# A change to a kernel

A Trainium2 kernel in raw Bass. Each change is traced through the code before it is run; then its result is given, and at the end why.

## The inputs

From the reference program:

~~~python
kernel_name = 'mk_lm_tower_d2_tok_ids512_r4_a0b03f'
~~~

The reference program's inputs, by name, type and shape:

~~~text
x: int32 [4, 512]
itok_BS_0_4999: int32 [4, 512]
fside_BS_numeric_value: float32 [4, 512]
mask_BS_i1_0: int32 [4, 512]
L0_tok_event_table: float32 [5000, 128]
L0_tok_value_table: float32 [1250, 128]
L0_tok_w1: float32 [1, 64]
L0_tok_b1: float32 [64]
L0_tok_w2: float32 [64, 128]
L0_tok_b2: float32 [128]
L0_attn_Wq: float32 [128, 128]
L0_attn_bq: float32 [128]
L0_attn_Wk: float32 [128, 128]
L0_attn_bk: float32 [128]
L0_attn_Wv: float32 [128, 128]
L0_attn_bv: float32 [128]
L0_attn_Wo: float32 [128, 128]
L0_attn_bo: float32 [128]
L0_ffn_Wq: float32 [128, 1024]
L0_ffn_bq: float32 [1024]
L0_ffn_keys: float32 [8, 2, 64, 64]
L0_ffn_w_down: float32 [4096, 128]
L0_ffn_w_up: float32 [4096, 128]
L1_attn_w_q: float32 [128, 512]
L1_attn_w_k: float32 [128, 512]
L1_attn_w_v: float32 [128, 512]
L1_attn_w_out: float32 [512, 128]
L1_attn_b_out: float32 [128]
L1_ffn_gate_weight: float32 [128, 16]
L1_ffn_w1: float32 [16, 128, 128]
L1_ffn_b1: float32 [16, 128]
L1_ffn_w2: float32 [16, 128, 128]
L1_ffn_b2: float32 [16, 128]
~~~

## The kernel

This version passes the check below. Parts that the changes do not touch are left out, as marked.

~~~python
import concourse.bass as bass
from concourse import mybir
from contextlib import ExitStack
def tower(nc, x_idx, val_idx, num_rows, mask_idx, event_table, value_table, tok_w1, tok_b1, tok_w2b2,
          a0_wqkv, a0_bqkv, a0_wo, a0_bo, pk_wqT, pk_bq, pk_keys, pk_down, pk_up,
          a1_wq, a1_wk, a1_wv, a1_wo, a1_bo, moe_gate, moe_w1, moe_b1, moe_w2, moe_b2, out):
    F32, BF16, F32R = mybir.dt.float32, mybir.dt.bfloat16, mybir.dt.float32r
    I32, U32 = mybir.dt.int32, mybir.dt.uint32
    ALU, ACT, AX = mybir.AluOpType, mybir.ActivationFunctionType, mybir.AxisListType
    ds = bass.ds
    P = 128
    B, S, D = 4, 512, 128
    TPB = S // P
    NT = B * TPB
    EPS = 1e-5
    HD = tok_w1.shape[0]
    H = 8
    UNITS = H * TPB
    DH0 = D // H
    AUG = 32
    HPG = P // AUG
    DH1 = 64
    NK, TOP = 64, 8
    HK = H * TOP
    NU, NV = 128, 32
    HALF = P // 2
    GT = 16
    GP = HALF // GT
    IG = 4
    NE, CAP = 16, S // 16 * 2
    EP = 32
    EMB = (0, 4, 5, 6)
    GATED = 9
    with ExitStack() as ctx:
        def sb(name, shape, dt=F32):
            return ctx.enter_context(nc.sbuf_tensor(name, shape, dt))
        def sem(name):
            return ctx.enter_context(nc.semaphore(name))
        bank = [ctx.enter_context(nc.psum_tensor(f"bank{i}", [P, 512], F32))[:, :] for i in range(2)]
        quad = ctx.enter_context(nc.psum_tensor("quad", [P, 4, 512], F32))
        bank += [quad[:, i, :] for i in range(4)]
        bank += [ctx.enter_context(nc.psum_tensor(f"bank{i}", [P, 512], F32))[:, :] for i in (6, 7)]
        h = sb("h", [P, NT * D])
        ident = sb("ident", [P, P])
        ones = sb("ones", [P, P])
        mhalf = sb("mhalf", [P, TPB * H])
        phalf = sb("phalf", [P, TPB * H])
        def h_tile(t):
            return h[:, ds(t * D, D)]
# ... lines 50 to 54 left out
        xnT = sb("xnT", [P, S])
# ... lines 56 to 69 left out
        class Scope:
            def __init__(self):
                self.stack = ExitStack()
            def sb(self, name, shape, dt=F32):
                return self.stack.enter_context(nc.sbuf_tensor(name, shape, dt))
            def close(self):
                self.stack.close()
        class AttentionMemory:
            def __init__(self, n, sc, k_parts):
                self.qT = sc.sb(n + "_qT", [P, H, S], F32R)
                self.kT = sc.sb(n + "_kT", [P, k_parts, H, S], F32R)
                self.v = sc.sb(n + "_v", [P, TPB, H, P], F32R)
                self.eT = sc.sb(n + "_eT", [P, 2, 2, TPB, S], F32R)
                self.e = sc.sb(n + "_e", [P, 3, S])
                self.en = sc.sb(n + "_en", [P, 3, S])
                self.negmax = sc.sb(n + "_negmax", [P, 4])
                self.rowsum = sc.sb(n + "_rowsum", [P, 4])
                self.rrec = sc.sb(n + "_rrec", [P, 4])
# ... lines 88 to 110 left out
        sC = Scope()
        relu_in = sC.sb("relu_in", [P, NV, P])
        vals_t = sC.sb("vals", [P, NV * P])
        vals = vals_t[:].rearrange("p (v t) -> p v t", v=NV)
        one_u_t = sC.sb("one_u", [P, NU, HALF], BF16)
        iota_u_t = sC.sb("iota_u", [P, NU, HALF], BF16)
        one_u, iota_u = one_u_t[:], iota_u_t[:]
        one_v = sC.sb("one_v", [P, NV, HALF], BF16)
        w_v = sC.sb("w_v", [P, 3, NV, HALF], BF16)
        iota8 = sC.sb("iota8", [P, 1, TOP])
        wqT_s = vals_t[:, 0:1024].rearrange("p (h d) -> p h d", h=H)
        keys_s = vals_t[:, 1024:2048].rearrange("p (h n) -> p h n", h=H)
        bqb_s = vals_t[:, 2048:3072].rearrange("p (h t) -> p h t", h=H)
        keyw = sC.sb("keyw", [P, H * P])
        keyb = sC.sb("keyb", [P, H * P])
        sc = sC.sb("sc", [P, H, 2, NK])
        m8 = sC.sb("m8", [P, H, 2, TOP])
        i8 = sC.sb("i8", [P, H, 2, TOP], U32)
        i8f = sC.sb("i8f", [P, H, TOP])
        g_sb = sC.sb("g_sb", [P, 2, GT * NV])
# ... lines 131 to 142 left out
        pT = sC.sb("pT", [P, HALF])
        pres = sC.sb("pres", [P, 2, HALF])
        psp = sC.sb("psp", [P, 3, HALF], BF16)
# ... lines 146 to 172 left out
        consts, v_zero = sem("consts_ready"), sem("v0_cleared")
# ... lines 174 to 179 left out
            def __init__(self, n):
                self.var = sem(n + "_var_ready")
                self.rstd = sem(n + "_rstd_ready")
                self.xn = sem(n + "_xn_ready")
                self.ps = sem(n + "_xnT_in_psum")
                self.sb = sem(n + "_xnT_in_sbuf")
# ... lines 186 to 207 left out
        augT_ps, augT_act, augT_dve = sem("augT_in_psum"), sem("augT_by_act"), sem("augT_by_dve")
        p1_ps, p1_hi, p1_lo = sem("proj1_in_psum"), sem("proj1_hi"), sem("proj1_lo")
        bq_b, kw_ps, kw_sb = sem("bq_spread"), sem("keyw_in_psum"), sem("keyw_in_sbuf")
        sc_ps, sc_raw, sc_sb, best, pexp, uvp_rdy = sem("scores_in_psum"), sem("scores_copied"), sem("scores_ready"), sem("best_ready"), sem("pexp"), sem("uvp_ready")
        uvpT_ps, uvpT_sb, onehot = sem("uvpT_in_psum"), sem("uvpT_in_sbuf"), sem("onehot_ready")
        g_cp, vals_pool = sem("g_copied"), sem("vals_by_pool")
        i8f_rdy = sem("second_index_as_float")
        place_rdy, ext_rdy, psp_rdy, third_w = sem("second_place_one_hot"), sem("second_index_picked"), sem("weight_parts_ready"), sem("third_weight_part")
        g_ps, vals_rdy, in_ps, relu_rdy = sem("g_in_psum"), sem("vals_ready"), sem("inner_in_psum"), sem("relu_ready")
        ffn_ps, ffn_add = sem("ffn_in_psum"), sem("ffn_added")
        lg_ps, lg_sb, lg_exp_in, lg_exp, aff_rdy = sem("gate_in_psum"), sem("gate_max"), sem("gate_exp_in"), sem("gate_exp"), sem("aff_ready")
# ... lines 219 to 224 left out
        def _(sp):
# ... lines 226 to 243 left out
            sp.dma_start(wu_t[:], pk_up).then_inc(ld_exp, 16)
            sp.wait_ge(a0.add, B)
            sp.dma_start(vals_t[:, 0:1024], pk_wqT).then_inc(ld_pk, 16)
            sp.dma_start(vals_t[:, 1024:2048], pk_keys).then_inc(ld_pk, 16)
# ... lines 248 to 261 left out
        def _(pool):
# ... lines 263 to 267 left out
            nc.gpsimd.affine_select(out=ident[:], in_=ident[:], compare_op=ALU.not_equal, fill=1.0, base=0,
                                    pattern=[[-1, P]], channel_multiplier=1).then_inc(consts, 1)
            def gather(b):
                for t in range(b * TPB, (b + 1) * TPB):
                    for rows, idx, table in ((ev_rows, idx_e, event_table), (vv_rows, idx_v, value_table)):
                        nc.gpsimd.indirect_dma_start(
                            out=rows[:, t * D:(t + 1) * D], out_offset=None, in_=table,
                            in_offset=bass.IndirectOffsetOnAxis(ap=idx[:, t:t + 1].bitcast(U32), axis=0)).then_inc(gath[b], 16)
            pool.wait_ge(ld_idx, 32)
            gather(0)
            gather(1)
            def rstd_step(ln, i, n):
                pool.wait_ge(ln.var, i + 1)
                nc.gpsimd.tensor_tensor(rstd[:, 0:n], veps[:, 0:n], mhalf[:, 0:n], ALU.pow).then_inc(ln.rstd, 1)
            def normalise(a, b):
                m = a.mem
                for s in range(UNITS):
                    pool.wait_ge(a.rc, b * UNITS + s + 1)
                    if s >= 3:
                        pool.wait_ge(a.tr, b * UNITS + s - 2)
                    nc.gpsimd.tensor_tensor(m.en[:, s % 3, :], m.e[:, s % 3, :],
                                            m.rrec[:, s % 4:s % 4 + 1].to_broadcast([P, S]),
                                            ALU.mult).then_inc(a.nr, 1)
            def powers0(b):
                rstd_step(lnB, b, TPB)
                if isinstance(b, int) and b == 0:
                    gather(2)
                    gather(3)
                pool.wait_ge(sig2, b + 1)
                nc.gpsimd.tensor_tensor(st0[:, 2], st0[:, 1], phalf[:].rearrange("p (j h) -> p j h", j=TPB),
                                        ALU.pow).then_inc(sigma, 1)
# ... lines 299 to 302 left out
            normalise(a0, B - 1)
            pool.wait_ge(a0.add, B)
            nc.gpsimd.iota(iota_u, [[1, NU], [0, HALF]], base=0, channel_multiplier=0,
                           allow_small_or_imprecise_dtypes=True).then_inc(consts, 1)
            nc.gpsimd.iota(iota8[:], [[0, 1], [1, TOP]], base=0, channel_multiplier=0,
                           allow_small_or_imprecise_dtypes=True).then_inc(consts, 1)
            def scores_bias(t):
                for q in range(2):
                    pool.wait_ge(sc_raw, t * 2 + q + 1)
                    part = sc[:, 4 * q:4 * q + 4].rearrange("p h a n -> p (h a n)")
                    nc.gpsimd.tensor_tensor(part, part, keyb[:, q * 512:(q + 1) * 512], ALU.add).then_inc(sc_sb, 1)
            def pick_second(t):
                pool.wait_ge(i8f_rdy, t + 1)
                pool.wait_ge(place_rdy, t + 1)
                nc.gpsimd.tensor_tensor(ext[:, 1].rearrange("p (h k) a -> p h k a", h=H),
                                        ext[:, 1].rearrange("p (h k) a -> p h k a", h=H),
                                        i8f[:].unsqueeze(2).to_broadcast([P, H, TOP, TOP]),
                                        ALU.mult).then_inc(ext_rdy, 1)
            def third_part(t):
                pool.wait_ge(psp_rdy, t + 1)
                for n in range(2):
                    tok = slice(n * HALF // 2, (n + 1) * HALF // 2)
                    nc.gpsimd.tensor_tensor(w_v[:, 2, :, tok], one_v[:, :, tok],
                                            psp[:, 2, tok].unsqueeze(1).to_broadcast([P, NV, HALF // 2]),
                                            ALU.mult).then_inc(third_w, 1)
            def weigh_second(t):
                for c in range(GP):
                    pool.wait_ge(g_cp, t * GP + c + 1)
                    span = slice(HALF + c * GT, HALF + (c + 1) * GT)
                    nc.gpsimd.tensor_tensor(vals[:, :, span], relu_in[:, :, span],
                                            g_sb[:, c % 2, :].rearrange("p (t v) -> p v t", v=NV),
                                            ALU.mult).then_inc(vals_pool, 1)
            rstd_step(lnC, 0, 1)
            scores_bias(0)
            pick_second(0)
            rstd_step(lnC, 1, 1)
            third_part(0)
            scores_bias(1)
            with pool.Fori(0, NT - 2) as t:
                weigh_second(t)
                pick_second(t + 1)
                rstd_step(lnC, t + 2, 1)
                third_part(t + 1)
                scores_bias(t + 2)
            weigh_second(NT - 2)
            pick_second(NT - 1)
            third_part(NT - 1)
            weigh_second(NT - 1)
            rstd_step(lnD, 0, TPB)
            with pool.Fori(0, B - 1) as b:
# ... lines 353 to 358 left out
        def _(act):
            def copy_xnT(ln, i, n=S, src=None, dst=None):
                act.wait_ge(ln.ps, i + 1)
                nc.scalar.copy(xnT[:, 0:n] if dst is None else dst,
                               bank[7][:, 0:n]).then_inc(ln.sb, 1)
            def attention(a, b, next_ln=None):
                m = a.mem
                def exp(s):
                    act.wait_ge(a.mx, b * UNITS + s + 1)
                    if s >= 3:
                        act.wait_ge(a.nr, b * UNITS + s - 2)
                    nc.scalar.activation(m.e[:, s % 3, :], bank[s % 2][:, :], ACT.Exp,
                                         bias=m.negmax[:, s % 4:s % 4 + 1],
                                         accum_out=m.rowsum[:, s % 4:s % 4 + 1]).then_inc(a.ex, 1)
                def expT_hi(s):
                    hd, j = s // TPB, s % TPB
                    act.wait_ge(a.tr, b * UNITS + s + 1)
                    if j == 0 and hd >= 2:
                        act.wait_ge(a.pv, b * UNITS + TPB * (hd - 1))
                    nc.scalar.copy(m.eT[:, hd % 2, 0, :, j * P:(j + 1) * P],
                                   bank[2 + s % 2].rearrange("p (c n) -> p c n", c=TPB)).then_inc(a.hi, 1)
                def outT(g):
                    act.wait_ge(a.pv, b * UNITS + TPB * a.group * (g + 1))
                    nc.scalar.copy(a.oT[:, g, :], bank[4 + g % 2]).then_inc(a.ots, 1)
                for s in range(UNITS + 9):
                    if s < UNITS:
                        exp(s)
                    if 0 <= s - 3 < UNITS:
                        expT_hi(s - 3)
                    done = s - 8
                    if done > 0 and done % (TPB * a.group) == 0:
                        outT(done // (TPB * a.group) - 1)
                    if s == UNITS + 4 and next_ln is not None:
                        copy_xnT(next_ln, b + 1)
# ... lines 393 to 396 left out
            def heads0(b):
                act.wait_ge(qkv_sb, b * TPB + TPB)
                nc.scalar.square(k2, k4).then_inc(squares, 1)
                nc.scalar.copy(ka[:, :, :, 0:DH0], k4)
                act.wait_ge(dev_rdy, b + 1)
                nc.scalar.square(dev2, dev).then_inc(squares, 1)
                nc.scalar.square(q2, q4).then_inc(squares, 1)
                act.drain()
                act.wait_ge(k_aug_rdy, b + 1)
                nc.scalar.copy(k_st[:, :, :, 0, :].bitcast(F32R), k_aug[:].unsqueeze(2).to_broadcast([P, TPB * H, 2, AUG])).then_inc(st_hi, 1)
                act.wait_ge(v_zero, 1)
                for a in range(HPG):
                    last = nc.scalar.copy(mB.v[:, :, a:H:HPG, a * AUG:a * AUG + DH0],
                                          qkv0[:, :, 2 * D:].rearrange("p j (g a d) -> p j g a d", a=HPG, d=DH0)[:, :, :, a, :])
                last.then_inc(v0_hi, 1)
                for n in range(H):
                    act.wait_ge(augT_ps, b * 2 * H + n + 1)
                    nc.scalar.copy(mB.kT[:, 0, n, :], bank[n % 4][:, :]).then_inc(augT_act, 1)
                    if n == 3:
                        act.wait_ge(nf, b + 1)
                        nc.scalar.activation(st0[:, 6], st0[:, 5], ACT.Exp, scale=-1.0).then_inc(enf, 1)
                act.wait_ge(aug, b + 1)
                nc.scalar.copy(q_st[:, :, 0:2, :].bitcast(F32R), q_aug[:].unsqueeze(2).to_broadcast([P, TPB * H, 2, AUG])).then_inc(st_hi, 1)
                for n in range(0, H, 2):
                    act.wait_ge(augT_ps, b * 2 * H + H + n + 1)
                    nc.scalar.copy(mB.qT[:, n, :], bank[n % 4][:, :]).then_inc(augT_act, 1)
            copy_xnT(lnB, 0)
            heads0(0)
            with act.Fori(0, B - 1) as b:
                attention(a0, b, lnB)
                heads0(b + 1)
            attention(a0, B - 1)
            for n, (dst, src) in enumerate(((keyw, 0), (keyw, 1), (keyb, 2), (keyb, 3))):
                act.wait_ge(kw_ps, n + 1)
                nc.scalar.copy(dst[:, (src % 2) * 512:(src % 2) * 512 + 512], bank[src][:, :]).then_inc(kw_sb, 1)
            def relu_inner(t):
                if not (isinstance(t, int) and t == 0):
                    act.wait_ge(vals_rdy, t * GP)
                    act.wait_ge(vals_pool, t * GP)
                for g in range(NV // IG):
                    act.wait_ge(in_ps, t * (NV // IG) + g + 1)
                    nc.scalar.activation(relu_in[:, IG * g:IG * g + IG, :],
                                         bank[g % 2][:, :].rearrange("p (v t) -> p v t", v=IG),
                                         ACT.Relu).then_inc(relu_rdy, 1)
            def softmax_exp(t):
                act.wait_ge(best, t + 1)
                nc.scalar.activation(pe_[:], pe_[:], ACT.Exp).then_inc(pexp, 1)
            def copy_xnT_tile(t):
                if not (isinstance(t, int) and t == 0):
                    act.wait_ge(in_ps, t * (NV // IG))
                copy_xnT(lnC, t, P)
            def copy_uvpT(t):
                act.wait_ge(uvpT_ps, t + 1)
                for dst, c in ((uT, 1), (vT, 2), (pT, 3)):
                    for q in range(2):
                        last = nc.scalar.copy(dst[q * HALF:(q + 1) * HALF, :],
                                              bank[7][q * HALF:(q + 1) * HALF,
                                                      c * P + q * HALF:c * P + (q + 1) * HALF])
                last.then_inc(uvpT_sb, 1)
            def copy_scores(t):
                if not (isinstance(t, int) and t == 0):
                    act.wait_ge(best, t)
                for q in range(2):
                    act.wait_ge(sc_ps, t * 2 + q + 1)
                    nc.scalar.copy(sc[:, 4 * q:4 * q + 4].rearrange("p h a n -> p (h a n)"),
                                   bank[q][:, :]).then_inc(sc_raw, 1)
            def second_index(t):
                act.wait_ge(best, t + 1)
                if not (isinstance(t, int) and t == 0):
                    act.wait_ge(ext_rdy, t)
                nc.scalar.copy(i8f[:], i8[:, :, 1, :]).then_inc(i8f_rdy, 1)
            def copy_weights(t):
                for c in range(GP):
                    act.wait_ge(g_ps, t * GP + c + 1)
                    if c >= 2:
                        act.wait_ge(vals_pool, t * GP + c - 1)
                    nc.scalar.copy(g_sb[:, c % 2, :], quad[:, 2 * (c % 2) + 1, :]).then_inc(g_cp, 1)
            copy_xnT_tile(0)
            copy_scores(0)
            relu_inner(0)
# ... lines 477 to 495 left out
            def heads1(b):
                for n in range(2 * H + TPB):
                    act.wait_ge(p1_ps, b * (2 * H + TPB) + n + 1)
                    src = bank[n % 4][:, :]
                    if n < H:
                        nc.scalar.mul(mD.qT[:, n, :], src, a1.scale).then_inc(p1_hi, 1)
                    elif n < 2 * H:
                        nc.scalar.copy(mD.kT[:, 0, n - H, :], src).then_inc(p1_hi, 1)
                    else:
                        nc.scalar.copy(mD.v[:, n - 2 * H, :, 0:DH1],
                                       src.rearrange("p (h d) -> p h d", h=H)).then_inc(p1_hi, 1)
            copy_xnT(lnD, 0)
            heads1(0)
# ... lines 509 to 512 left out
            for b in range(B):
                act.wait_ge(lnE.ps, b + 1)
                nc.scalar.copy(xnT[:], bank[7][:, :])
                nc.scalar.copy(xnT_all[:, b * S:(b + 1) * S], bank[7][:, :]).then_inc(lnE.sb, 1)
            act.wait_ge(lg_exp_in, 1)
            nc.scalar.activation(logit, logit, ACT.Exp).then_inc(lg_exp, 1)
            def gelu(b, e):
                act.wait_ge(hid_ps, b * NE + e + 1)
                if isinstance(b, int) and b == 0 and e < 2:
                    pass
                else:
                    act.wait_ge(y_ps, b * NE + e - 1)
                nc.scalar.activation(hidT[:, e % 2, :], bank[e % 2][:, :], ACT.Gelu_apprx_tanh,
                                     bias=b1e[:, e:e + 1]).then_inc(hid_sb, 1)
            def keep_y0(e):
                act.wait_ge(y_ps, e + 1)
                nc.scalar.copy(y0[:, e, :], bank[2 + e % 2]).then_inc(y0_sb, 1)
            gelu(0, 0)
            act.wait_ge(affT_ps, 1)
# ... lines 532 to 543 left out
        def _(dve):
            V = nc.vector
            def ln_stats(ln, first, n):
                for j in range(n):
                    V.bn_stats(stats[:, j, :], h_tile(first + j))
                dve.drain()
                for j in range(n):
                    V.bn_aggr(mv[:, j, :], stats[:, j, :])
                dve.drain()
                V.tensor_scalar(veps[:, 0:n], mv[:, 0:n, 1], EPS, None, ALU.add).then_inc(ln.var, 1)
            def ln_scale(ln, i, first, n):
                if ln is lnE and i:
                    dve.wait_ge(ln.ps, i)
                dve.wait_ge(ln.rstd, i + 1)
                for j in range(n):
                    last = V.tensor_scalar(xn[:, j, :], h_tile(first + j), mv[:, j, 0:1], rstd[:, j:j + 1],
                                           ALU.subtract, ALU.mult)
                last.then_inc(ln.xn, 1)
            def layer_norm(ln, i, first, n):
                ln_stats(ln, first, n)
                ln_scale(ln, i, first, n)
            def attention(a, b, next_ln=None):
                m = a.mem
                def rowmax(s):
                    dve.wait_ge(a.qk, b * UNITS + s + 1)
                    V.tensor_reduce(m.negmax[:, s % 4:s % 4 + 1], bank[s % 2][:, :], AX.X, ALU.max,
                                    negate=True).then_inc(a.mx, 1)
                def invert(s):
                    dve.wait_ge(a.ex, b * UNITS + s + 1)
                    if s >= 4:
                        dve.wait_ge(a.nr, b * UNITS + s - 3)
                    V.reciprocal(m.rrec[:, s % 4:s % 4 + 1], m.rowsum[:, s % 4:s % 4 + 1]).then_inc(a.rc, 1)
                def expT_lo(s):
                    hd, j = s // TPB, s % TPB
                    dve.wait_ge(a.hi, b * UNITS + s + 1)
                    part = m.eT[:, hd % 2, :, :, j * P:(j + 1) * P]
                    V.tensor_tensor(part[:, 1], bank[2 + s % 2].rearrange("p (c n) -> p c n", c=TPB),
                                    part[:, 0].bitcast(F32), ALU.subtract).then_inc(a.lo, 1)
                for s in range(UNITS + 4):
                    if s < UNITS:
                        rowmax(s)
                    if 0 <= s - 1 < UNITS:
                        invert(s - 1)
                    if 0 <= s - 4 < UNITS:
                        expT_lo(s - 4)
                    if s == UNITS and next_ln is not None:
                        ln_stats(next_ln, (b + 1) * TPB, TPB)
                    if s == UNITS + 2 and next_ln is not None:
                        ln_scale(next_ln, b + 1, (b + 1) * TPB, TPB)
            def residual(a, b):
                dve.wait_ge(a.proj, b + 1)
                V.tensor_tensor(h[:, ds(b * S, S)], h[:, ds(b * S, S)], bank[6], ALU.add).then_inc(a.add, 1)
# ... lines 596 to 604 left out
            def embed(b):
                span = slice(b * S, (b + 1) * S)
                dve.wait_ge(emb_ps, b + 1)
                V.tensor_tensor(h[:, span].rearrange("p (j d) -> p j d", j=TPB),
                                bank[EMB[b]][:, :].rearrange("p (j d) -> p j d", j=TPB),
                                mask_f[:, b * TPB:(b + 1) * TPB].unsqueeze(2).to_broadcast([P, TPB, D]), ALU.mult)
                dve.wait_ge(gath[b], 16 * 2 * TPB)
                V.tensor_tensor(ev_rows[:, span], ev_rows[:, span], vv_rows[:, span], ALU.add)
                dve.drain()
                V.tensor_tensor(h[:, span], h[:, span], ev_rows[:, span], ALU.add).then_inc(h_ready, 1)
                dve.drain()
            def heads0(b, before=None):
                def wide(s):
                    return st0[:, s].unsqueeze(3).to_broadcast([P, TPB, H, DH0])
# ... lines 619 to 687 left out
            dve.wait_ge(ld_pk, 48)
            V.tensor_copy(bqb_s, bq_s[:].unsqueeze(2).to_broadcast([P, H, P])).then_inc(bq_b, 1)
            def half_max():
                for n in range(2 * H):
                    V.max(m8[:, n // 2, n % 2, :], sc[:, n // 2, n % 2, :])
                dve.drain()
            def half_index(q):
                for n in range(q * H, q * H + H):
                    V.max_index(i8[:, n // 2, n % 2, :], m8[:, n // 2, n % 2, :], sc[:, n // 2, n % 2, :])
            def pair_scores():
                V.tensor_tensor(pair_s[:], m8[:, :, 0, :].unsqueeze(3).to_broadcast([P, H, TOP, TOP]),
                                m8[:, :, 1, :].unsqueeze(2).to_broadcast([P, H, TOP, TOP]), ALU.add)
            def pair_best():
                for n in range(H):
                    V.max(b8[:, n, :], pair_s[:, n].rearrange("p a b -> p (a b)"))
                dve.drain()
                V.tensor_tensor(pe_[:], b8[:], b8[:, :, 0:1].to_broadcast([P, H, TOP]),
                                ALU.subtract).then_inc(best, 1)
                for n in range(H):
                    V.max_index(bi[:, n, :], b8[:, n, :], pair_s[:, n].rearrange("p a b -> p (a b)"))
                dve.drain()
            def expert_numbers(t):
                flat = bi[:].rearrange("p h k -> p (h k)")
                V.tensor_scalar(bab[:, 1], flat, TOP - 1, None, ALU.bitwise_and)
                V.tensor_scalar(bab[:, 0], flat, 3, None, ALU.logical_shift_right)
                dve.wait_ge(pexp, t + 1)
                V.tensor_reduce(pz[:, 0], pe_[:], AX.X, ALU.add)
                dve.drain()
                for s in (1, 0):
                    last = V.tensor_tensor(ext[:, s], bab[:, s].unsqueeze(2).to_broadcast([P, HK, TOP]),
                                           iota8[:].to_broadcast([P, HK, TOP]), ALU.is_equal)
                    if s:
                        last.then_inc(place_rdy, 1)
                V.reciprocal(pz[:, 1], pz[:, 0])
                dve.drain()
# ... lines 723 to 729 left out
                V.tensor_reduce(ij[:, 0], ext[:, 0], AX.X, ALU.add)
                dve.wait_ge(ext_rdy, t + 1)
                V.tensor_reduce(ij[:, 1], ext[:, 1], AX.X, ALU.add)
                dve.drain()
# ... lines 734 to 738 left out
                V.scalar_tensor_tensor(uvp[:, 1], jhi[:].unsqueeze(1).to_broadcast(both), -float(NV),
                                       ij[:, 1:2].to_broadcast(both), ALU.mult, ALU.add).then_inc(uvp_rdy, 1)
            def one_hots(t, meanwhile=None):
                dve.wait_ge(uvpT_sb, t + 1)
                V.tensor_copy(psp[:, 0], pT[:])
                V.tensor_tensor(one_v[:], iota_u[:, 0:NV, :], vT[:].unsqueeze(1).to_broadcast([P, NV, HALF]),
                                ALU.is_equal)
                dve.drain()
                V.tensor_tensor(pres[:, 0], pT[:], psp[:, 0], ALU.subtract)
                V.tensor_tensor(w_v[:, 0], one_v[:], psp[:, 0].unsqueeze(1).to_broadcast([P, NV, HALF]), ALU.mult)
                if meanwhile is not None:
                    meanwhile()
                dve.drain()
                V.tensor_copy(psp[:, 1], pres[:, 0])
                dve.drain()
                V.tensor_tensor(psp[:, 2], pres[:, 0], psp[:, 1], ALU.subtract).then_inc(psp_rdy, 1)
                V.tensor_tensor(w_v[:, 1], one_v[:], psp[:, 1].unsqueeze(1).to_broadcast([P, NV, HALF]), ALU.mult)
                for c in range(GP):
                    tok = slice(c * GT, (c + 1) * GT)
                    V.tensor_tensor(one_u[:, :, tok], iota_u[:, :, tok],
                                    uT[:, tok].unsqueeze(1).to_broadcast([P, NU, GT]),
                                    ALU.is_equal).then_inc(onehot, 1)
            def weigh(t, c):
                dve.wait_ge(g_ps, t * GP + c + 1)
                if c == 0:
                    dve.wait_ge(relu_rdy, (t + 1) * (NV // IG))
                span = slice(c * GT, (c + 1) * GT)
                V.tensor_tensor(vals[:, :, span], relu_in[:, :, span],
                                quad[:, 2 * (c % 2), :].rearrange("p (t v) -> p v t", v=NV),
                                ALU.mult).then_inc(vals_rdy, 1)
            def ffn_residual(t):
                dve.wait_ge(ffn_ps, t + 1)
                V.tensor_tensor(h_tile(t), h_tile(t), bank[6][:, 0:D], ALU.add).then_inc(ffn_add, 1)
            dve.wait_ge(kw_sb, 4)
            dve.wait_ge(consts, 3)
            layer_norm(lnC, 0, 0, 1)
            dve.wait_ge(sc_sb, 2)
            ln_stats(lnC, 1, 1)
            half_max()
# ... lines 778 to 784 left out
            def spread_and_best(t):
                dve.wait_ge(sc_sb, 2 * (t + 2))
                weigh(t, 0)
                half_max()
# ... lines 789 to 809 left out
            def heads1(b, before=None):
                for n in range(2 * H + TPB):
# ... lines 812 to 815 left out
                    if n < H:
                        half = mD.qT[DH1:P, n, :]
                        V.scalar_tensor_tensor(half, src[DH1:P, :], a1.scale, half.bitcast(F32),
                                               ALU.mult, ALU.subtract).then_inc(p1_lo, 1)
                    elif n < 2 * H:
                        V.tensor_tensor(mD.kT[:, 1, n - H, :], src, mD.kT[:, 0, n - H, :].bitcast(F32),
                                        ALU.subtract).then_inc(p1_lo, 1)
                    else:
                        part = mD.v[:, n - 2 * H, :, :]
                        V.tensor_tensor(part[:, :, DH1:P], src.rearrange("p (h d) -> p h d", h=H),
                                        part[:, :, 0:DH1].bitcast(F32), ALU.subtract).then_inc(p1_lo, 1)
            layer_norm(lnD, 0, 0, TPB)
            heads1(0)
# ... lines 829 to 868 left out
            def add_y0(e):
                for j in range(TPB):
                    last = V.scalar_tensor_tensor(h[:, j * D:(j + 1) * D], y0[:, e, j * D:(j + 1) * D],
                                                  gN[:, j * P + e:j * P + e + 1], h[:, j * D:(j + 1) * D],
                                                  ALU.mult, ALU.add)
                return last
# ... lines 875 to 897 left out
        def _(pe):
            mm, tp = nc.tensor.matmul, nc.tensor.transpose
            def transpose_xn(ln, i, n=TPB):
                pe.wait_ge(ln.xn, i + 1)
                for j in range(n):
                    last = tp(bank[7][:, j * P:(j + 1) * P], xn[:, j, :], ident[:])
                last.then_inc(ln.ps, 1)
            def attention(a, b, logits, next_ln=None):
                m = a.mem
                def expT(s):
                    pe.wait_ge(a.nr, b * UNITS + s + 1)
                    if s >= 2:
                        pe.wait_ge(a.lo, b * UNITS + s - 1)
                    for c in range(TPB):
                        last = tp(bank[2 + s % 2][:, c * P:(c + 1) * P], m.en[:, s % 3, c * P:(c + 1) * P], ident[:])
                    last.then_inc(a.tr, 1)
                def pv(s):
                    hd, c = s // TPB, s % TPB
                    g = hd // a.group
                    if c == 0:
                        pe.wait_ge(a.lo, b * UNITS + TPB * (hd + 1))
                    if s % (TPB * a.group) == 0 and g >= 2:
                        pe.wait_ge(a.ots, b * a.groups + g - 1)
                    for part in range(2):
                        last = mm(bank[4 + g % 2], m.v[:, c, hd, :], m.eT[:, hd % 2, part, c, :],
                                  start=(hd % a.group == 0 and c == 0 and part == 0),
                                  stop=(hd % a.group == a.group - 1 and c == TPB - 1 and part == 1))
                    last.then_inc(a.pv, 1)
                for s in range(UNITS + 8):
                    if s < UNITS:
                        if s >= 2:
                            pe.wait_ge(a.ex, b * UNITS + s - 1)
                        logits(s)
                    if 0 <= s - 3 < UNITS:
                        expT(s - 3)
                    if s >= 8:
                        pv(s - 8)
                    if s == UNITS + 3 and next_ln is not None:
                        transpose_xn(next_ln, b + 1)
            def project(a, b, wo, bo):
                pe.wait_ge(a.ots, b * a.groups + a.groups)
                for j in range(TPB):
                    dst = bank[6][:, j * D:(j + 1) * D]
                    for g in range(a.groups):
                        mm(dst, a.oT[:, g, j * P:(j + 1) * P], wo(g), start=(g == 0), stop=False)
                    last = mm(dst, ones[0:1, :], bo, start=False, stop=True)
                last.then_inc(a.proj, 1)
            pe.wait_ge(ld_tok, 80)
            pe.wait_ge(tanh_done, B + 1)
            for b in range(B):
# ... lines 948 to 950 left out
                last.then_inc(emb_ps, 1)
            pe.wait_ge(consts, 1)
            pe.wait_ge(ld_a0, 64)
            def logits0(s):
                hd, j = s // TPB, s % TPB
                mm(bank[s % 2][:, :], mB.qT[:, hd, j * P:(j + 1) * P], mB.kT[:, 0, hd, :],
                   start=True, stop=True).then_inc(a0.qk, 1)
            def project0(b):
                project(a0, b, lambda g: wo0[:, g, :], bo0[:])
            def heads0(b, before=None):
                pe.wait_ge(lnB.sb, b + 1)
                for j in range(TPB):
                    mm(bank[j][:, 0:3 * D], xnT[:, j * P:(j + 1) * P], wqkv0[:], start=True, stop=True).then_inc(qkv_ps, 1)
                if before is not None:
                    project0(before)
                pe.wait_ge(qkv_sb, b * TPB + TPB)
                for n in range(2 * H):
                    if n % H == 0:
                        pe.wait_ge(st_lo, 2 * b + n // H + 1)
                    if n >= 4:
                        if n - 4 < H or n % 2 == 0:
                            pe.wait_ge(augT_act, b * 12 + (n - 3 if n - 4 < H else H + (n - 4 - H) // 2 + 1))
                        else:
                            pe.wait_ge(augT_dve, b * 4 + (n - 4 - H) // 2 + 1)
                    for j in range(TPB):
                        row = j * H + n % H
                        src = q_st[:, row, :, :].rearrange("p q a -> p (q a)") if n >= H else \
                            k_st[:, row, :, :, :].rearrange("p q r a -> p (q r a)")
                        last = tp(bank[n % 4][:, j * P:(j + 1) * P], src, ident[:])
                    last.then_inc(augT_ps, 1)
                pe.wait_ge(v0_lo, b + 1)
                pe.wait_ge(augT_act, b * 12 + 12)
                pe.wait_ge(augT_dve, b * 4 + 4)
# ... lines 984 to 992 left out
            for k, lhs in enumerate((wqT_s, bqb_s)):
                for q in range(2):
                    for n in range(H // 2):
                        hd = q * (H // 2) + n
                        last = mm(bank[2 * k + q][:, n * P:(n + 1) * P], lhs[:, hd, :], keys_s[:, hd, :],
                                  start=True, stop=True)
                    last.then_inc(kw_ps, 1)
            pe.wait_ge(kw_sb, 4)
            pe.wait_ge(ld_exp, 32)
            def scores(t):
                pe.wait_ge(lnC.sb, t + 1)
                if not (isinstance(t, int) and t == 0):
                    pe.wait_ge(relu_rdy, t * (NV // IG))
                for q in range(2):
                    mm(bank[q][:, :], xnT[:, 0:P], keyw[:, q * 512:(q + 1) * 512],
                       start=True, stop=True).then_inc(sc_ps, 1)
            def transpose_uvp(t):
                pe.wait_ge(uvp_rdy, t + 1)
                for n in range(3):
                    last = tp(bank[7][:, (n + 1) * P:(n + 2) * P], uvp[:, n].rearrange("p q k -> p (q k)"), ident[:])
                last.then_inc(uvpT_ps, 1)
            def inner(t):
                for g in range(NV // IG):
                    if g < 2:
                        pe.wait_ge(sc_raw, t * 2 + g + 1)
                    else:
                        pe.wait_ge(relu_rdy, t * (NV // IG) + g - 1)
                    for q in range(IG):
                        last = mm(bank[g % 2][:, q * P:(q + 1) * P], wd[:, IG * g + q, :], xnT[:, 0:P],
                                  start=True, stop=True)
                    last.then_inc(in_ps, 1)
            def spread(t):
                for c in range(GP):
                    pe.wait_ge(onehot, t * GP + c + 1)
                    if c % 2 == 0:
                        pe.wait_ge(third_w, 2 * t + c // 2 + 1)
                    if c >= 2:
                        pe.wait_ge(vals_rdy, t * GP + c - 1)
                        pe.wait_ge(g_cp, t * GP + c - 1)
                    for i in range(GT):
                        for q in range(2):
                            rows = slice(q * HALF, (q + 1) * HALF)
                            tok = c * GT + i
                            for s in range(3):
                                last = mm(quad[:, 2 * (c % 2) + q, i * NV:(i + 1) * NV], one_u[rows, :, tok],
                                          w_v[rows, s, :, tok], start=(s == 0), stop=(s == 2))
                    last.then_inc(g_ps, 1)
            def combine(t, between=None):
                pe.wait_ge(vals_rdy, (t + 1) * GP)
                pe.wait_ge(vals_pool, (t + 1) * GP)
                for v in range(NV):
                    if v == 3 * NV // 4 and between is not None:
                        between()
                    last = mm(bank[6][:, 0:D], vals[:, v, :], wu[:, v, :], start=(v == 0), stop=(v == NV - 1))
                last.then_inc(ffn_ps, 1)
            def next_scores(t):
                pe.wait_ge(uvpT_sb, t)
                transpose_xn(lnC, t, 1)
                scores(t)
# ... lines 1052 to 1067 left out
            def logits1(s):
                hd, j = s // TPB, s % TPB
                for part in range(2):
                    last = mm(bank[s % 2][:, :], mD.qT[:, hd, j * P:(j + 1) * P], mD.kT[:, part, hd, :],
                              start=(part == 0), stop=(part == 1))
                last.then_inc(a1.qk, 1)
            def project1(b):
                pe.wait_ge(ld_wo1, 16)
                project(a1, b, lambda g: wo1[:, g, :], bo1[:])
# ... lines 1077 to 1108 left out
            def up(b, e):
                if not (isinstance(b, int) and b == 0 and e < 2):
                    pe.wait_ge(hid_sb, b * NE + e - 1)
                mm(bank[e % 2][:, :], w1e[:, e, :], xnT_all[:, ds(b * S, S)], start=True, stop=True).then_inc(hid_ps, 1)
            def down(b, e):
                pe.wait_ge(hid_sb, b * NE + e + 1)
                for j in range(TPB):
                    last = mm(bank[2 + e % 2][:, j * D:(j + 1) * D], hidT[:, e % 2, j * P:(j + 1) * P], w2e[:, e, :],
                              start=True, stop=True)
                last.then_inc(y_ps, 1)
            def b2_term(b):
                if b >= 2:
                    pe.wait_ge(y_add, b - 1)
                for j in range(TPB):
                    last = mm(bank[4 + b % 2][:, j * D:(j + 1) * D], gT[b * EP:(b + 1) * EP, j * P:(j + 1) * P],
                              b2e[b * EP:(b + 1) * EP, :], start=True, stop=True)
                last.then_inc(b2_ps, 1)
# ... lines 1126 to 1151 left out
_OUT = ((4, 512, 128), "float32")
def kernel(**inputs):
# ... lines 1154 to 1157 left out
    P, H, NK = 128, 8, 64
    c = np.ascontiguousarray
    def twice(w):
        return c(np.broadcast_to(w.reshape(P, 8, 1, 64), (P, 8, 2, 64))).reshape(P, 1024)
# ... lines 1162 to 1200 left out
    aps = {k: nc.dram_tensor("in_" + k, a.shape, mybir.dt.from_np(a.dtype), kind="ExternalInput").ap()
           for k, a in arrays.items()}
    out = nc.dram_tensor("out_0", _OUT[0], mybir.dt.float32, kind="ExternalOutput").ap()
# ... lines 1204 to 1207 left out
~~~

## The check

Each version is built for the chip and then run in the instruction-level simulator with its race detector on. The run must end, and the outputs must be finite and agree with the reference within bounds. A version can fail by a data race, a semaphore race, a deadlock, NaN or inf, wrong values, a read of memory that it has not written, or a refusal by the build. The simulator fills memory that was never written with NaN and refuses most reads of bytes that still belong to an earlier tile. The race detector takes semaphore waits and drains, with what follows from them, as order. Queue order serves between TensorE's matmuls and transposes, except in the row-tile case below; on another engine it does not order a compute instruction's write after an earlier compute instruction's read, whatever the distance. It also counts as data races, when nothing orders them, two engines on one PSUM bank and 32-partition quadrant, reads included; two matmuls from different row tiles of one tiling mode into one bank and quadrant; and two Pool instructions in which different Q7 cores both read or both write the same 16 partitions, the cores being counted from each operand's start partition. A wait on an engine's compute instruction covers its earlier compute instructions. Most reads of SBUF or PSUM bytes last written under another tensor's name are refused, padding included.

## Change 1, to the kernel above

~~~diff
--- before.py
+++ after.py
@@ -40,6 +40,8 @@
         quad = ctx.enter_context(nc.psum_tensor("quad", [P, 4, 512], F32))
         bank += [quad[:, i, :] for i in range(4)]
         bank += [ctx.enter_context(nc.psum_tensor(f"bank{i}", [P, 512], F32))[:, :] for i in (6, 7)]
+        def spread_out(c, q):
+            return quad[:, 2 * (c % 2):2 * (c % 2) + 2, :].rearrange("p k (t q v) -> p (k t) q v", q=2, v=NV)[:, :, q, :]
         h = sb("h", [P, NT * D])
         ident = sb("ident", [P, P])
         ones = sb("ones", [P, P])
@@ -116,13 +118,14 @@
         iota_u_t = sC.sb("iota_u", [P, NU, HALF], BF16)
         one_u, iota_u = one_u_t[:], iota_u_t[:]
         one_v = sC.sb("one_v", [P, NV, HALF], BF16)
-        w_v = sC.sb("w_v", [P, 3, NV, HALF], BF16)
+        w_v = sC.sb("w_v", [P, 3, 2, NV, HALF], BF16)
         iota8 = sC.sb("iota8", [P, 1, TOP])
         wqT_s = vals_t[:, 0:1024].rearrange("p (h d) -> p h d", h=H)
         keys_s = vals_t[:, 1024:2048].rearrange("p (h n) -> p h n", h=H)
         bqb_s = vals_t[:, 2048:3072].rearrange("p (h t) -> p h t", h=H)
         keyw = sC.sb("keyw", [P, H * P])
-        keyb = sC.sb("keyb", [P, H * P])
+        keyb = sC.sb("keyb", [1, 2, H * P], F32R)
+        ones_r = sC.sb("ones_r", [1, P], F32R)
         sc = sC.sb("sc", [P, H, 2, NK])
         m8 = sC.sb("m8", [P, H, 2, TOP])
         i8 = sC.sb("i8", [P, H, 2, TOP], U32)
@@ -208,11 +211,12 @@
         augT_ps, augT_act, augT_dve = sem("augT_in_psum"), sem("augT_by_act"), sem("augT_by_dve")
         p1_ps, p1_hi, p1_lo = sem("proj1_in_psum"), sem("proj1_hi"), sem("proj1_lo")
         bq_b, kw_ps, kw_sb = sem("bq_spread"), sem("keyw_in_psum"), sem("keyw_in_sbuf")
-        sc_ps, sc_raw, sc_sb, best, pexp, uvp_rdy = sem("scores_in_psum"), sem("scores_copied"), sem("scores_ready"), sem("best_ready"), sem("pexp"), sem("uvp_ready")
+        sc_ps, sc_sb, best, pexp, uvp_rdy = sem("scores_in_psum"), sem("scores_in_sbuf"), sem("best_ready"), sem("pexp"), sem("uvp_ready")
         uvpT_ps, uvpT_sb, onehot = sem("uvpT_in_psum"), sem("uvpT_in_sbuf"), sem("onehot_ready")
         g_cp, vals_pool = sem("g_copied"), sem("vals_by_pool")
+        kb_lo = sem("keyb_lo")
         i8f_rdy = sem("second_index_as_float")
-        place_rdy, ext_rdy, psp_rdy, third_w = sem("second_place_one_hot"), sem("second_index_picked"), sem("weight_parts_ready"), sem("third_weight_part")
+        place_rdy, ext_rdy, psp_rdy, w_second = sem("second_place_one_hot"), sem("second_index_picked"), sem("weight_parts_ready"), sem("second_half_weights")
         g_ps, vals_rdy, in_ps, relu_rdy = sem("g_in_psum"), sem("vals_ready"), sem("inner_in_psum"), sem("relu_ready")
         ffn_ps, ffn_add = sem("ffn_in_psum"), sem("ffn_added")
         lg_ps, lg_sb, lg_exp_in, lg_exp, aff_rdy = sem("gate_in_psum"), sem("gate_max"), sem("gate_exp_in"), sem("gate_exp"), sem("aff_ready")
@@ -306,11 +310,8 @@
                            allow_small_or_imprecise_dtypes=True).then_inc(consts, 1)
             nc.gpsimd.iota(iota8[:], [[0, 1], [1, TOP]], base=0, channel_multiplier=0,
                            allow_small_or_imprecise_dtypes=True).then_inc(consts, 1)
-            def scores_bias(t):
-                for q in range(2):
-                    pool.wait_ge(sc_raw, t * 2 + q + 1)
-                    part = sc[:, 4 * q:4 * q + 4].rearrange("p h a n -> p (h a n)")
-                    nc.gpsimd.tensor_tensor(part, part, keyb[:, q * 512:(q + 1) * 512], ALU.add).then_inc(sc_sb, 1)
+            nc.gpsimd.memset(w_v[:], 0.0)
+            nc.gpsimd.memset(ones_r[:].bitcast(F32), 1.0).then_inc(consts, 1)
             def pick_second(t):
                 pool.wait_ge(i8f_rdy, t + 1)
                 pool.wait_ge(place_rdy, t + 1)
@@ -318,13 +319,15 @@
                                         ext[:, 1].rearrange("p (h k) a -> p h k a", h=H),
                                         i8f[:].unsqueeze(2).to_broadcast([P, H, TOP, TOP]),
                                         ALU.mult).then_inc(ext_rdy, 1)
-            def third_part(t):
+            def weights_second(t):
                 pool.wait_ge(psp_rdy, t + 1)
                 for n in range(2):
                     tok = slice(n * HALF // 2, (n + 1) * HALF // 2)
-                    nc.gpsimd.tensor_tensor(w_v[:, 2, :, tok], one_v[:, :, tok],
-                                            psp[:, 2, tok].unsqueeze(1).to_broadcast([P, NV, HALF // 2]),
-                                            ALU.mult).then_inc(third_w, 1)
+                    for k in range(3):
+                        last = nc.gpsimd.tensor_tensor(w_v[HALF:P, k, 1, :, tok], one_v[HALF:P, :, tok],
+                                                       psp[HALF:P, k, tok].unsqueeze(1).to_broadcast([HALF, NV, HALF // 2]),
+                                                       ALU.mult)
+                    last.then_inc(w_second, 1)
             def weigh_second(t):
                 for c in range(GP):
                     pool.wait_ge(g_cp, t * GP + c + 1)
@@ -333,20 +336,17 @@
                                             g_sb[:, c % 2, :].rearrange("p (t v) -> p v t", v=NV),
                                             ALU.mult).then_inc(vals_pool, 1)
             rstd_step(lnC, 0, 1)
-            scores_bias(0)
             pick_second(0)
             rstd_step(lnC, 1, 1)
-            third_part(0)
-            scores_bias(1)
+            weights_second(0)
             with pool.Fori(0, NT - 2) as t:
                 weigh_second(t)
                 pick_second(t + 1)
                 rstd_step(lnC, t + 2, 1)
-                third_part(t + 1)
-                scores_bias(t + 2)
+                weights_second(t + 1)
             weigh_second(NT - 2)
             pick_second(NT - 1)
-            third_part(NT - 1)
+            weights_second(NT - 1)
             weigh_second(NT - 1)
             rstd_step(lnD, 0, TPB)
             with pool.Fori(0, B - 1) as b:
@@ -426,9 +426,12 @@
                 attention(a0, b, lnB)
                 heads0(b + 1)
             attention(a0, B - 1)
-            for n, (dst, src) in enumerate(((keyw, 0), (keyw, 1), (keyb, 2), (keyb, 3))):
+            for n in range(2):
                 act.wait_ge(kw_ps, n + 1)
-                nc.scalar.copy(dst[:, (src % 2) * 512:(src % 2) * 512 + 512], bank[src][:, :]).then_inc(kw_sb, 1)
+                nc.scalar.copy(keyw[:, n * 512:(n + 1) * 512], bank[n][:, :]).then_inc(kw_sb, 1)
+            for n in range(2):
+                act.wait_ge(kw_ps, n + 3)
+                nc.scalar.copy(keyb[:, 0, n * 512:(n + 1) * 512], bank[2 + n][0:1, :]).then_inc(kw_sb, 1)
             def relu_inner(t):
                 if not (isinstance(t, int) and t == 0):
                     act.wait_ge(vals_rdy, t * GP)
@@ -459,7 +462,7 @@
                 for q in range(2):
                     act.wait_ge(sc_ps, t * 2 + q + 1)
                     nc.scalar.copy(sc[:, 4 * q:4 * q + 4].rearrange("p h a n -> p (h a n)"),
-                                   bank[q][:, :]).then_inc(sc_raw, 1)
+                                   bank[q][:, :]).then_inc(sc_sb, 1)
             def second_index(t):
                 act.wait_ge(best, t + 1)
                 if not (isinstance(t, int) and t == 0):
@@ -470,7 +473,7 @@
                     act.wait_ge(g_ps, t * GP + c + 1)
                     if c >= 2:
                         act.wait_ge(vals_pool, t * GP + c - 1)
-                    nc.scalar.copy(g_sb[:, c % 2, :], quad[:, 2 * (c % 2) + 1, :]).then_inc(g_cp, 1)
+                    nc.scalar.copy(g_sb[:, c % 2, :].rearrange("p (t v) -> p t v", v=NV), spread_out(c, 1)).then_inc(g_cp, 1)
             copy_xnT_tile(0)
             copy_scores(0)
             relu_inner(0)
@@ -741,18 +744,20 @@
             def one_hots(t, meanwhile=None):
                 dve.wait_ge(uvpT_sb, t + 1)
                 V.tensor_copy(psp[:, 0], pT[:])
+                dve.drain()
+                V.tensor_tensor(pres[:, 0], pT[:], psp[:, 0], ALU.subtract)
+                dve.drain()
+                V.tensor_copy(psp[:, 1], pres[:, 0])
+                dve.drain()
+                V.tensor_tensor(psp[:, 2], pres[:, 0], psp[:, 1], ALU.subtract)
                 V.tensor_tensor(one_v[:], iota_u[:, 0:NV, :], vT[:].unsqueeze(1).to_broadcast([P, NV, HALF]),
-                                ALU.is_equal)
-                dve.drain()
-                V.tensor_tensor(pres[:, 0], pT[:], psp[:, 0], ALU.subtract)
-                V.tensor_tensor(w_v[:, 0], one_v[:], psp[:, 0].unsqueeze(1).to_broadcast([P, NV, HALF]), ALU.mult)
+                                ALU.is_equal).then_inc(psp_rdy, 1)
                 if meanwhile is not None:
                     meanwhile()
                 dve.drain()
-                V.tensor_copy(psp[:, 1], pres[:, 0])
-                dve.drain()
-                V.tensor_tensor(psp[:, 2], pres[:, 0], psp[:, 1], ALU.subtract).then_inc(psp_rdy, 1)
-                V.tensor_tensor(w_v[:, 1], one_v[:], psp[:, 1].unsqueeze(1).to_broadcast([P, NV, HALF]), ALU.mult)
+                for k in range(3):
+                    V.tensor_tensor(w_v[0:HALF, k, 0], one_v[0:HALF],
+                                    psp[0:HALF, k].unsqueeze(1).to_broadcast([HALF, NV, HALF]), ALU.mult)
                 for c in range(GP):
                     tok = slice(c * GT, (c + 1) * GT)
                     V.tensor_tensor(one_u[:, :, tok], iota_u[:, :, tok],
@@ -764,13 +769,16 @@
                     dve.wait_ge(relu_rdy, (t + 1) * (NV // IG))
                 span = slice(c * GT, (c + 1) * GT)
                 V.tensor_tensor(vals[:, :, span], relu_in[:, :, span],
-                                quad[:, 2 * (c % 2), :].rearrange("p (t v) -> p v t", v=NV),
+                                spread_out(c, 0).rearrange("p t v -> p v t"),
                                 ALU.mult).then_inc(vals_rdy, 1)
             def ffn_residual(t):
                 dve.wait_ge(ffn_ps, t + 1)
                 V.tensor_tensor(h_tile(t), h_tile(t), bank[6][:, 0:D], ALU.add).then_inc(ffn_add, 1)
-            dve.wait_ge(kw_sb, 4)
-            dve.wait_ge(consts, 3)
+            for n in range(2):
+                dve.wait_ge(kw_sb, n + 3)
+                part = keyb[:, :, n * 512:(n + 1) * 512]
+                V.tensor_tensor(part[:, 1], bank[2 + n][0:1, :], part[:, 0].bitcast(F32), ALU.subtract).then_inc(kb_lo, 1)
+            dve.wait_ge(consts, 4)
             layer_norm(lnC, 0, 0, 1)
             dve.wait_ge(sc_sb, 2)
             ln_stats(lnC, 1, 1)
@@ -998,14 +1006,18 @@
                                   start=True, stop=True)
                     last.then_inc(kw_ps, 1)
             pe.wait_ge(kw_sb, 4)
+            pe.wait_ge(kb_lo, 2)
+            pe.wait_ge(consts, 4)
             pe.wait_ge(ld_exp, 32)
             def scores(t):
                 pe.wait_ge(lnC.sb, t + 1)
                 if not (isinstance(t, int) and t == 0):
                     pe.wait_ge(relu_rdy, t * (NV // IG))
                 for q in range(2):
-                    mm(bank[q][:, :], xnT[:, 0:P], keyw[:, q * 512:(q + 1) * 512],
-                       start=True, stop=True).then_inc(sc_ps, 1)
+                    span = slice(q * 512, (q + 1) * 512)
+                    mm(bank[q][:, :], xnT[:, 0:P], keyw[:, span], start=True, stop=False)
+                    mm(bank[q][:, :], ones_r[:], keyb[:, 0, span], start=False, stop=False)
+                    mm(bank[q][:, :], ones_r[:], keyb[:, 1, span], start=False, stop=True).then_inc(sc_ps, 1)
             def transpose_uvp(t):
                 pe.wait_ge(uvp_rdy, t + 1)
                 for n in range(3):
@@ -1014,7 +1026,7 @@
             def inner(t):
                 for g in range(NV // IG):
                     if g < 2:
-                        pe.wait_ge(sc_raw, t * 2 + g + 1)
+                        pe.wait_ge(sc_sb, t * 2 + g + 1)
                     else:
                         pe.wait_ge(relu_rdy, t * (NV // IG) + g - 1)
                     for q in range(IG):
@@ -1025,17 +1037,17 @@
                 for c in range(GP):
                     pe.wait_ge(onehot, t * GP + c + 1)
                     if c % 2 == 0:
-                        pe.wait_ge(third_w, 2 * t + c // 2 + 1)
+                        pe.wait_ge(w_second, 2 * t + c // 2 + 1)
                     if c >= 2:
                         pe.wait_ge(vals_rdy, t * GP + c - 1)
                         pe.wait_ge(g_cp, t * GP + c - 1)
                     for i in range(GT):
-                        for q in range(2):
-                            rows = slice(q * HALF, (q + 1) * HALF)
-                            tok = c * GT + i
-                            for s in range(3):
-                                last = mm(quad[:, 2 * (c % 2) + q, i * NV:(i + 1) * NV], one_u[rows, :, tok],
-                                          w_v[rows, s, :, tok], start=(s == 0), stop=(s == 2))
+                        half_pair = GT // 2
+                        out_cols = slice(i % half_pair * 2 * NV, (i % half_pair + 1) * 2 * NV)
+                        for k in range(3):
+                            last = mm(quad[:, 2 * (c % 2) + i // half_pair, out_cols], one_u[:, :, c * GT + i],
+                                      w_v[:, k, :, :, c * GT + i].rearrange("p q v -> p (q v)"),
+                                      start=(k == 0), stop=(k == 2))
                     last.then_inc(g_ps, 1)
             def combine(t, between=None):
                 pe.wait_ge(vals_rdy, (t + 1) * GP)
~~~

### Trace

1. The diff, hunk by hunk.
- `spread_out(c, q)`: a view over two banks of `quad`, `2*(c%2)` and `2*(c%2)+1`, selecting half q.
- `w_v` grows to [P,3,2,NV,HALF] bf16; `keyb` becomes [1,2,1024] F32R; new `ones_r` [1,P] F32R.
- Semaphores: `sc_raw` goes, `kb_lo` is new, `third_w` becomes `w_second`.
- Pool: `scores_bias` goes; memsets of `w_v` and `ones_r`, fourth `consts` increment; `weights_second` writes `w_v[HALF:P, k, 1]`.
- ACT: `keyb[:, 0]` copied from row 0 of banks 2 and 3; `copy_scores` increments `sc_sb`; `copy_weights` reads `spread_out(c, 1)`.
- DVE: `one_hots` reordered, writes `w_v[0:HALF, k, 0]`; `weigh` reads `spread_out(c, 0)`; `keyb[:, 1]` written, `kb_lo`; `consts` wait 4.
- PE: new waits; `scores` adds two K=1 matmuls; `inner` waits on `sc_sb`; `spread` uses full 128-row matmuls.

2. Banks. `bank += [quad[:, i, :] for i in range(4)]` makes quad[0..3] banks 2 to 5. New `spread` writes `quad[:, 2*(c%2) + i//8, out_cols]`, `out_cols` of 64 columns. For c=0: i=0 gives quad[0] columns 0:64, i=7 quad[0] 448:512, i=8 quad[1] 0:64, i=15 quad[1] 448:512. Each 64-column block is (q v). The view "p k (t q v)" has t = 512/64 = 8, so (k t) = 16 = GT tokens. Writer and view agree. Both halves q=0 and q=1 now lie interleaved in both banks of the pair.

3. Readers of that pair. Before the change DVE read `quad[:, 2*(c%2), :]` and ACT read `quad[:, 2*(c%2)+1, :]`, one bank each. Now:
- DVE `weigh(t, c)`: `dve.wait_ge(g_ps, t*GP+c+1)`, at c=0 also `relu_rdy`, then reads `spread_out(c, 0)` on 128 partitions.
- ACT `copy_weights(t)`: `act.wait_ge(g_ps, t*GP+c+1)`, for c≥2 `vals_pool`, then reads `spread_out(c, 1)` on 128 partitions.
GP = 64/16 = 4. t=0, c=0: both are released by g_ps=1, both read banks 2 and 3. c=1: g_ps=2, banks 4 and 5. c=3 at t=15: g_ps=64, banks 4 and 5.

4. Does anything order the two reads of one c? DVE before ACT: the ACT copy waits on `g_ps` and `vals_pool`. PE increments `g_ps` for c after waiting `vals_rdy ≥ t*GP+c-1`, which covers DVE's read of c-2 only. `vals_pool` comes from Pool's `weigh_second`, which waits `g_cp` only. ACT's `vals_rdy` wait in `relu_inner(t)` is `t*GP`, the previous tile. A `relu_inner(t+1)` issued ahead of `copy_weights(t)` would wait for all four reads of tile t, but then PE at c=2 waits `g_cp ≥ t*GP+1` while DVE waits g_ps for c=2, a cycle that the passing code cannot hold. ACT before DVE: `weigh` has no wait on `g_cp` or `vals_pool`; `relu_rdy ≥ (t+1)*8` comes from `relu_inner(t)`. The order of ACT's calls and most of `spread_and_best` are left out. For c=1 the printed `weigh` waits on g_ps alone, and PE's g_ps for c=1 waits on neither reader. The printed `spread_and_best` puts `dve.wait_ge(sc_sb, 2*(t+2))` before `weigh(t, 0)`; `sc_sb` now comes from ACT's `copy_scores(t+1)`, which could cover at most copies issued earlier, and the diff adds no wait per c. The Trainium skill, "PSUM — Partial Sum Buffer", states that ScalarE and VectorE on one bank and quadrant collide, read against read and at disjoint columns included. The check counts the same pair as a data race. The suspicion stands, from tile 0.

5. Earlier PSUM pair: banks 2 and 3 for `keyb`. DVE waits `kw_sb ≥ n+3`; ACT's third increment is the bank 2 copy, the fourth the bank 3 copy. DVE reads bank 2 after ACT's bank 2 read, while ACT may be on bank 3, a different bank. n=1 waits 4. PE rewrites these banks in `spread` after `pe.wait_ge(kb_lo, 2)`. Closed by those waits. The removed `dve.wait_ge(kw_sb, 4)` is replaced by the n=1 wait.

6. `consts`. Increments: affine_select 1, iotas 2 and 3, `ones_r` memset 4; this agrees with the old wait of 3. DVE and PE wait 4, and by the check's rule that wait covers the earlier `w_v` memset. Pool's own write in `weights_second(0)` follows `psp_rdy ≥ 1`, which DVE raises after `consts ≥ 4`. So the zero blocks `w_v[0:HALF, k, 1]` and `w_v[HALF:P, k, 0]` are written before PE reads them.

7. `scores`. `keyb[:, 0]` by ACT (kw_sb 4), `keyb[:, 1]` by DVE (kb_lo 2), `ones_r` by Pool (consts 4): all written before the first read. One group per bank: start on the K=128 matmul, two K=1 matmuls at partition 0 accumulate hi and lo. Row 0 suffices since `bqb_s` is a broadcast along t, making every output row equal. The two K=1 matmuls share a row tile; the K=128 one starts at row 0 as well. Whether the build accepts an F32R operand produced by a memset through `bitcast(F32)`, the Trainium skill does not say; this stays an open risk of refusal.

8. Removal of `scores_bias`. `sc_sb` still counts 2 per tile: DVE waits 2 at t=0 and `2*(t+2)` later; PE `inner` waits `t*2+g+1`, the old `sc_raw` values. ACT's overwrite of `sc` still waits `best ≥ t`. The removed Pool waits were on `sc_raw` only, and the counts hold.

9. `one_hots`. psp0, drain, pres, drain, psp1, drain, psp2, `one_v` with `psp_rdy`; a drain precedes the `w_v` products. `psp_rdy` on the later instruction covers psp2. DVE's `w_v` writes precede the first `onehot` increment, which PE waits on. Pool's token halves 0:32 and 32:64 raise `w_second` to 2t+1 and 2t+2, matching c=0 and c=2. The rewrite of `one_v` for t+1 against Pool's reads for t had the same shape before with `third_part`; its ordering runs through `w_second` → g_ps → `weigh`, with the call order left out.

10. Pool operands in `weights_second`. Output and both inputs start at partition 64 with 64 partitions, so cores are counted from 64 there, while the memset counted from 0. The memset is ordered before by step 6. Consecutive `weights_second` instructions use the same start, hence the same core mapping. Neighbours `rstd_step` and `weigh_second` touch other tensors.

11. Values and space. With `w_v` block-diagonal, contracting over 128 rows gives half q only from its own 64 rows, as before. Each group of three finishes before the next start in that bank. `w_v` grows from 12,288 to 24,576 bytes; `keyb` from 4,096 to 8,192; `ones_r` 512: 16,896 more per partition. The total cannot be formed, since other tensors are left out, so a refusal for space is possible but unshown.

12. Weighing. A refusal (space, F32R producer) would come first but rests on unseen lines. The unordered ACT and DVE reads of the same `quad` banks are counted by the detector on every schedule, first at tile 0. The forecast is a data race on PSUM.

Verdict before the run: it fails with a data race (chance of passing: 4 in 100).

### Result

The version failed with a data race.

~~~text
RaceCondition: Serialization hazard (Pool instruction with Q7 core 4 reading SBUF partitions 64-79 then Pool instruction with Q7 core 0 reading SBUF partitions 64-79): the earlier instruction is Pool instruction #185 and engine Pool is only synchronized with Pool instructions through #184 when the current instruction issues; two Q7 cores both reading, or both writing, the same 16 SBUF partitions at the same time can corrupt data and hang the Pool engine (seen on trn2 hardware). Make the Pool engine wait for the earlier instruction's completion before it issues the current one.
Earlier instruction:
I-478 :  PL TensorTensor wait:S[lnC_var_ready]>=2 out=[dt.float32@rstd_set:[[4, 128], [1, 1]]] in=[dt.float32@veps_set:[[4, 128], [1, 1]], dt.float32@mhalf_set:[[32, 128], [1, 1]]] op=AluOpType.pow  update:S[lnC_rstd_ready]++1
Current instruction:
I-480 :  PL TensorTensor wait:S[weight_parts_ready]>=1 out=[dt.bfloat16@w_v_set+788480:[[12288, 64], [64, 32], [1, 32]]] in=[dt.bfloat16@one_v_set+131072:[[2048, 64], [64, 32], [1, 32]], dt.bfloat16@psp_set+12288:[[192, 64], [0, 32], [1, 32]]] op=AluOpType.mult 
~~~

## Trying a fix

The message names Pool #185, `rstd_step(lnC, 1, 1)`: its operands start at partition 0, so core 4 reads 64-79. The next compute instruction, the first product of `weights_second(0)`, reads `one_v[HALF:P]` and `psp[HALF:P]` from start 64, so core 0 reads 64-79. Pool is synchronized only through #184. Step 10 compared tensors instead of cores. The change's half-height Pool operands set this off. The same slip follows at `weigh_second`: `g_cp` can rest on the first `w_second` increment of the tile, leaving the second open. Both borders need Pool's own completion: `lnC.rstd` t+2 at entry (`ext_rdy` at NT-1, after which no rstd step exists), then `w_second` 2t+2. Step 4's unordered bank reads also need `g_cp` before `weigh`.

~~~diff
--- before.py
+++ after.py
@@ -321,4 +321,8 @@
                                         ALU.mult).then_inc(ext_rdy, 1)
             def weights_second(t):
+                if isinstance(t, int) and t == NT - 1:
+                    pool.wait_ge(ext_rdy, NT)
+                else:
+                    pool.wait_ge(lnC.rstd, t + 2)
                 pool.wait_ge(psp_rdy, t + 1)
                 for n in range(2):
@@ -329,4 +333,5 @@
                                                        ALU.mult)
                     last.then_inc(w_second, 1)
+                pool.wait_ge(w_second, 2 * t + 2)
             def weigh_second(t):
                 for c in range(GP):
@@ -765,4 +770,5 @@
                                     ALU.is_equal).then_inc(onehot, 1)
             def weigh(t, c):
+                dve.wait_ge(g_cp, t * GP + c + 1)
                 dve.wait_ge(g_ps, t * GP + c + 1)
                 if c == 0:
~~~

Every move between start 0 and start 64 on Pool now follows a completed instruction, and its counts are reached by earlier Pool instructions only, so those waits cannot deadlock. ACT's copy of each `quad` pair now completes before DVE reads it. The main risk is a cycle through `g_cp`, if a left-out ACT call before `copy_weights` needs a later DVE result; this looks unlikely. Space does not change. A pass is likely. Chance of passing: 80 in 100.

The patched version passed the check.

The run confirms that the three hunks together pass the check; it was not made on a chip. The Pool waits cure the reported fault. The `g_cp` hunk was not tested alone. The try judged its risk of a cycle without the left-out lines, and the run ended without a deadlock; the hunk gives up the overlap of DVE's and ACT's reads of one `quad` pair. "after which no rstd step exists" is false: `rstd_step(lnD, 0, TPB)` follows. "compared tensors instead of cores" holds for the neighbours alone.

## Why change 1 failed

The check's text prints the rule: two Pool instructions with no completion between them race when different Q7 cores both read the same 16 partitions, counted from each operand's start, whatever the tensors.

In the passing kernel `third_part(0)` followed the same `rstd_step`, but its operands started at partition 0 too, so the cores matched.

The message reports harm seen on trn2. No run on a chip is shown here.

The trace in hindsight. The outcome was reached by a wrong cause. Step 4 decided it, on ACT and DVE sharing `quad` banks, partly resting on left-out call order; the failing run stopped before that point, since `spread(0)` waits `w_second ≥ 1`, and the patched version orders those reads, so no run shows that race or rules it out. Step 12's "a data race on PSUM" is false: the race is on SBUF, Pool against Pool. Step 10 closed its neighbours with "touch other tensors", which is true but not the test. Step 9 also rested on left-out order. The build accepted the 16,896 added bytes and the `ones_r` memset, settling the doubts of steps 7 and 11.

To carry over. When a change gives a Pool instruction operands that start at a partition other than its neighbours' start, compare core-to-partition maps with the Pool instructions before and after it, even on unrelated tensors. Where different cores both read or both write the same 16 partitions, find the drain or wait chain that orders the two instructions. When a PSUM layout changes, recheck that no two engines access one bank and 32-partition quadrant, reads included, or that a wait orders their accesses.
